# A change to a kernel

A Trainium2 kernel in Tile. Each change is traced through the code before it is run; then its result is given, and at the end why.

## The inputs

From the reference program:

~~~python
kernel_name = 'mk_conv_attn_hybrid_d2_conv_nchw256_60f345'
~~~

The reference program's inputs, by name, type and shape:

~~~text
x: float32 [1, 256, 64, 64]
L0_conv_Wq: float32 [256, 256]
L0_conv_Wk: float32 [256, 256]
L0_conv_Wv: float32 [256, 256]
L0_conv_Wout: float32 [256, 768]
L0_conv_bout: float32 [256]
L1_attn_Wq: float32 [256, 256]
L1_attn_bq: float32 [256]
L1_attn_Wk: float32 [256, 256]
L1_attn_bk: float32 [256]
L1_attn_Wv: float32 [256, 256]
L1_attn_bv: float32 [256]
L1_attn_W1: float32 [256, 256]
L1_attn_b1: float32 [256]
L1_attn_W2: float32 [256, 256]
L1_attn_b2: float32 [256]
L1_attn_g_ln: float32 [256]
L1_attn_beta_ln: float32 [256]
L1_attn_g_lnff: float32 [256]
L1_attn_beta_lnff: float32 [256]
L1_ffn_Wr: float32 [256, 8]
L1_ffn_br: float32 [8]
L1_ffn_W1: float32 [8, 256, 512]
L1_ffn_b1: float32 [8, 512]
L1_ffn_W2: float32 [8, 512, 256]
L1_ffn_b2: float32 [8, 256]
L1_ffn_gamma: float32 [256]
L1_ffn_beta: float32 [256]
~~~

## The kernel

This version passes the check below. Parts that the changes do not touch are left out, as marked.

~~~python
from contextlib import ExitStack
import numpy as np
import concourse.bass as bass
import concourse.tile as tile
from concourse import mybir
from concourse._compat import with_exitstack
from concourse.masks import make_identity
F32 = mybir.dt.float32
BF16 = mybir.dt.bfloat16
I32 = mybir.dt.int32
AF = mybir.ActivationFunctionType
ALU = mybir.AluOpType
AX = mybir.AxisListType
PSUM = bass.MemoryType.PSUM
P = 128
D = 256
DC = D // P
HW = 64
N = HW * HW
NT = N // P
NQ = N // 512
NE = 8
FF = 512
FC = FF // P
HALF = (8, 16, 32)
# ... lines 26 to 28 left out
def window_tables():
    p = np.arange(P)
    spread = np.zeros((32, 2, P), np.float32)
    for r in range(8):
        spread[r, 0] = p // 16 == r
        spread[r, 1] = p % 8 == r
# ... lines 35 to 38 left out
    out = [spread]
    ry = np.arange(8)
    for half in HALF:
        x = np.arange(2 * half + 15) - half + 1
        kx = np.arange(16)[:, None]
        inx = (x - kx >= 1 - half) & (x - kx <= half)
        ky = np.arange(8)[:, None]
        sides = [ky >= ry, np.ones((8, 8), bool), ky < ry]
        if half > 8:
            del sides[1]
        b = np.zeros((32, len(sides), 8, len(x)), np.float32)
        for s, iny in enumerate(sides):
            b[0:8, s] = np.where(iny, 0.0, BLOCKED)[:, :, None]
            b[8:24, s] = np.where(inx, 0.0, BLOCKED)[:, None, :]
        out.append(b)
    for half in HALF[1:]:
        n = half // 8
        b = np.zeros((32, 2, 16 * n, 8), np.float32)
        kx, rx = np.arange(8)[:, None], np.arange(8)[None]
        for s, inx in enumerate((kx >= rx, kx < rx)):
# ... lines 59 to 61 left out
        out.append(b)
    return [np.tile(o.reshape(32, -1), (4, 1)).reshape(P, *o.shape[1:]) for o in out]
def window_masks():
    return window_tables()
def columns(half, kb):
    return max(0, 16 * kb - half + 1), min(HW, 16 * kb + half + 16)
class Part:
    def __init__(self, wi, vertical, tile, side, r0, r1, c0, c1, b0, d0, group):
# ... lines 70 to 76 stand in the diff
        return (
            Part(self.wi, self.vertical, self.tile, self.side, self.r0, at, self.c0, self.c1, self.b0, self.d0, self.group),
            Part(self.wi, self.vertical, self.tile, self.side, at, self.r1, self.c0, self.c1, self.b0, self.d0, self.group),
        )
def packed(parts):
    out, room = [[]], 512
    parts = list(parts)
    while parts:
        part = parts.pop(0)
        if part.size <= room:
            out[-1].append(part)
            room -= part.size
            continue
        rows = room // (part.c1 - part.c0)
        if rows * (part.c1 - part.c0) >= 96:
            first, rest = part.split(rows)
            out[-1].append(first)
            parts.insert(0, rest)
        else:
            parts.insert(0, part)
        out.append([])
        room = 512
    return out
def beside(wi, X):
    n = HALF[wi] // 8
    for side, kX in ((0, X - n), (1, X + n)):
        if not 0 <= kX < 8:
            continue
        c0 = 8 * X + (1 if side and X - n >= 0 else 0)
        for m in range(4):
            lo, hi = max(0, 2 * m - n + 1), min(7, 2 * m + n) + 1
            yield Part(wi, True, (m, kX), side, 8 * lo, 8 * hi, c0, 8 * X + 8,
                       -8 * (2 * m - n + 1), -8 * X, (wi, X))
def above(wi, Y):
    half = HALF[wi]
    n = half // 8
    for side, kY in enumerate((Y - 1, Y, Y + 1) if n == 1 else (Y - n, Y + n)):
        if not 0 <= kY < 8:
            continue
        r0 = 8 * Y + (1 if kY > Y else 0)
        for m in range(4):
            c0, c1 = columns(half, m)
            yield Part(wi, False, (kY, m), side, r0, 8 * Y + 8, c0, c1, -8 * Y, -(16 * m - half + 1), (wi, Y))
@with_exitstack
def conv_attn_hybrid(ctx: ExitStack, tc: tile.TileContext, a, out):
    nc = tc.nc
    const = ctx.enter_context(tc.tile_pool(name="const", bufs=1))
    ident = const.tile([P, P], F32, name="ident")
    make_identity(nc, ident)
# ... lines 126 to 128 left out
    nc.vector.memset(eps5, 1e-5)
    tok = ctx.enter_context(tc.tile_pool(name="tok", bufs=1))
    t = tok.tile([P, NT, D], F32, name="t")
    window_attention(tc, a, t, eps5, ident)
    causal_attention(tc, a, t, ident, eps5, folded(tc, ctx, a, ident))
    experts(tc, a, t, out, ident, ones, eps5)
def window_attention(tc, a, t, eps5, ident):
    nc = tc.nc
# ... lines 137 to 156 stand in the diff
            nc.gpsimd.dma_start(out=s, in_=a[f"mask{i}"])
            tables.append(s)
        spread, biases, sides = tables[0], tables[1:4], [None] + tables[4:6]
        for i in range(NT):
            nc.sync.dma_start(out=t[:, i, :], in_=a["xT"][i * P : (i + 1) * P, :])
        bo = w.tile([P, D], F32, name="l0bo")
        nc.gpsimd.dma_start(out=bo, in_=a["L0_bout"].partition_broadcast(P))
        eps6 = w.tile([P, 1], F32, name="eps6")
        nc.vector.memset(eps6, 1e-6)
        def blocks(m, size, value):
            nc.gpsimd.memset(m, value)
            mv = m.rearrange("p (b s) -> p b s", s=size)
            nc.gpsimd.affine_select(
                out=mv, in_=mv, compare_op=ALU.is_ge, fill=0.0,
                base=0, pattern=[[-size, P // size], [0, size]], channel_multiplier=1,
            )
            nc.gpsimd.affine_select(
                out=mv, in_=mv, compare_op=ALU.is_ge, fill=0.0,
                base=size - 1, pattern=[[size, P // size], [0, size]], channel_multiplier=-1,
            )
        heads = w.tile([P, P], F32, name="heads")
# ... lines 178 to 183 stand in the diff
        spreadh = w.tile([P, P], F32, name="spreadh")
        pt = psum()
        wide = sm.tile([P, 4, 32], F32, name="wide", bufs=1)
        nc.vector.tensor_copy(wide, sums.unsqueeze(1).to_broadcast([P, 4, 32]))
        nc.tensor.transpose(pt[:, 0:P], wide.rearrange("p w j -> p (w j)"), ident)
        nc.vector.tensor_copy(spreadh, pt[:, 0:P])
        norm = []
        for c in range(DC):
            st = sm.tile([P, NQ, 6], F32, name="st")
            for j in range(NQ):
                nc.vector.bn_stats(out=st[:, j, :], in_=raws[j // 2][:, c, (j % 2) * 512 : (j % 2 + 1) * 512])
            mv = sm.tile([P, 2], F32, name="mv")
            nc.vector.bn_aggr(out=mv, in_=st)
            pm = psum()
            nc.tensor.matmul(pm[:, 0:1], lhsT=groups, rhs=mv[:, 0:1], start=True, stop=True)
            gm = w.tile([P, 1], F32, name=f"gm{c}")
            nc.vector.tensor_copy(gm, pm[:, 0:1])
            d2 = sm.tile([P, 1], F32, name="d2")
            nc.vector.tensor_sub(d2, mv[:, 0:1], gm)
            nc.vector.tensor_mul(d2, d2, d2)
            nc.vector.tensor_add(d2, d2, mv[:, 1:2])
            pv = psum()
            nc.tensor.matmul(pv[:, 0:1], lhsT=groups, rhs=d2, start=True, stop=True)
            rs = w.tile([P, 1], F32, name=f"rs{c}")
# ... lines 208 to 221 stand in the diff
    for name in ("Wq", "Wk", "Wv"):
        s = w.tile([P, DC, P], F32, name=f"l0{name}")
        nc.gpsimd.dma_start(out=s, in_=a["L0_" + name].rearrange("(c p) e -> p c e", p=P)[:, :, oc])
        ws.append(s)
    wq, wk, wv = ws
# ... lines 227 to 233 stand in the diff
    ikv = big.tile([P, 9, 9, 32], F32, name="ikv")
    counter = [0]
    def evacuate(dst, src):
        counter[0] += 1
        if counter[0] % 8 in (1, 3, 5, 6, 0):
# ... lines 239 to 557 stand in the diff
    return o
def statistics(nc, pool, src, mv):
    st = pool.tile([P, 6], F32, name="lnst", bufs=4)
    nc.vector.bn_stats(out=st, in_=src)
    nc.vector.bn_aggr(out=mv, in_=st)
def rsqrt(nc, var, eps):
    nc.scalar.activation(var, var, AF.Sqrt, bias=eps)
    nc.vector.reciprocal(var, var)
BIG = NT - 20
def folded(tc, ctx, a, ident):
    nc = tc.nc
    w = ctx.enter_context(tc.tile_pool(name="fold", bufs=1))
# ... lines 570 to 573 left out
    with ExitStack() as tmp:
        s = tmp.enter_context(tc.tile_pool(name="foldsm", bufs=1))
        ps = tmp.enter_context(tc.tile_pool(name="foldps", bufs=2, space=PSUM))
        wT = {}
        for name in ("Wq", "Wk"):
# ... lines 579 to 581 left out
            for e in range(DC):
                pt = ps.tile([P, D], F32, name="pf")
                for c in range(DC):
                    nc.tensor.transpose(pt[:, c * P : (c + 1) * P], src[:, c, e * P : (e + 1) * P], ident)
                nc.vector.tensor_copy(dst[:, e, :], pt)
# ... lines 587 to 593 left out
        for c in range(DC):
            pm = ps.tile([P, D], F32, name="pf")
# ... lines 596 to 617 left out
def causal_attention(tc, a, t, ident, eps5, fold):
    nc = tc.nc
    mm, mb, wvu, bvc = fold
    with ExitStack() as ctx:
        w = ctx.enter_context(tc.tile_pool(name="l1w", bufs=1))
        big = ctx.enter_context(tc.tile_pool(name="l1big", bufs=1))
        sm = ctx.enter_context(tc.tile_pool(name="l1sm", bufs=2))
        ps = ctx.enter_context(tc.tile_pool(name="l1ps", bufs=2, space=PSUM))
# ... lines 626 to 645 left out
        after = w.tile([NT, D + 1], F32, name="after")
        def tokens(g):
# ... lines 648 to 653 left out
            for c in range(DC):
                pt = ps.tile([P, 512], F32, name="pt")
# ... lines 656 to 660 left out
        def values(g):
            for j in range(4 * g, 4 * g + 4):
                pv = ps.tile([P, 512], F32, name="po")
                for c in range(DC):
                    nc.tensor.matmul(pv[:, 0 : D + 1], lhsT=xT[:, c, j * P : (j + 1) * P], rhs=wvu[:, c, :],
                                     start=(c == 0), stop=(c == DC - 1))
                nc.vector.tensor_add(v[:, j, 1:], pv[:, 0 : D + 1], bvc)
        def queries(g):
            qT = sm.tile([P, DC, 512], F32, name="qT", bufs=3)
            for e in range(DC):
                pp = ps.tile([P, 512], F32, name="pm")
# ... lines 672 to 677 left out
            sums = w.tile([P, DC, NT], F32, name="sums")
# ... lines 679 to 684 left out
            pv = ps.tile([P, 512], F32, name="po")
# ... lines 686 to 691 left out
        qTs, atts, ss = {}, {}, {}
# ... lines 693 to 730 left out
                pt = ps.tile([P, 512], F32, name="pt")
# ... lines 732 to 740 left out
            def add(at):
                if at == 0:
                    state["acc"] = ps.tile([P, 512], F32, name="po")
                acc, sT = state["acc"][:, 0 : D + 1], state.pop(at)
                for j, (b, m) in enumerate(groups[at]):
                    rhs = v[:, b // P, 0 : D + 1] if m == P else after
                    nc.tensor.matmul(acc, lhsT=sT[0:m, j * P : (j + 1) * P], rhs=rhs, start=(b == 0), stop=(m != P))
                if at == len(groups) - 1:
                    finish(acc)
            def finish(acc):
                if g not in atts:
                    atts[g] = (sm.tile([P, 4, D], F32, name="att", bufs=3), sm.tile([P, 4, 2], F32, name="mvs", bufs=3), [])
                att, mvs, done = atts[g]
                xn = normalised(nc, sm, t[:, i, :], stats[:, i, 0:1], stats[:, i, 1:2], "xn", 5)
                l = sm.tile([P, 1], F32, name="l")
                nc.vector.reciprocal(l, acc[:, 0:1])
                aj = att[:, i - 4 * g, :]
                nc.vector.scalar_tensor_tensor(aj, acc[:, 1:], l, xn, op0=ALU.mult, op1=ALU.add)
                statistics(nc, sm, aj, mvs[:, i - 4 * g, :])
                done.append(i)
                if len(done) == 4:
                    later.extend(layers(g))
# ... lines 763 to 770 left out
            def first():
                rsqrt(nc, mvs[:, :, 1], eps5)
                for j in range(4):
                    aj = att[:, j, :]
                    nc.vector.tensor_scalar(aj, aj, mvs[:, j, 0:1], mvs[:, j, 1:2], op0=ALU.subtract, op1=ALU.mult)
# ... lines 776 to 778 left out
                    pt = ps.tile([P, 512], F32, name="pt")
# ... lines 780 to 786 left out
                    pp = ps.tile([P, 512], F32, name="pm")
# ... lines 788 to 791 left out
            def last():
                y, hT = att, state["hT"]
                mvy = sm.tile([P, 4, 2], F32, name="mvy")
                for j in range(4):
                    py = ps.tile([P, 512], F32, name="pm")
                    for c in range(DC):
                        nc.tensor.matmul(py[:, 0:D], lhsT=hT[:, c, j * P : (j + 1) * P], rhs=wt["W2"][:, c, :],
                                         start=(c == 0), stop=(c == DC - 1))
                    nc.vector.tensor_add(y[:, j, :], py[:, 0:D], row["b2"])
                    statistics(nc, sm, y[:, j, :], mvy[:, j, :])
                rsqrt(nc, mvy[:, :, 1], eps5)
                for j in range(4):
                    yj, tj = y[:, j, :], t[:, 4 * g + j, :]
                    nc.vector.tensor_scalar(yj, yj, mvy[:, j, 0:1], mvy[:, j, 1:2], op0=ALU.subtract, op1=ALU.mult)
                    nc.gpsimd.tensor_mul(yj, yj, row["g_lnff"])
                    nc.gpsimd.tensor_add(tj, tj, row["beta_lnff"])
                    nc.gpsimd.tensor_add(tj, tj, yj)
            return [first, turn, hidden, last]
        later = []
        with tc.manual_schedule(engines={mybir.EngineType.PE}):
# ... lines 812 to 857 left out
    def rows(name, n=NE):
# ... lines 859 to 865 left out
    before = pool.tile([1, NE, NE], F32, name="before")
# ... lines 867 to 879 left out
        nc.vector.tensor_reduce(m, x, AX.X, ALU.max, negate=True)
        e, s = rows(name + "e", n), rows(name + "s", 1)
        nc.scalar.activation(e, x, AF.Exp, bias=m, accum_out=s)
# ... lines 883 to 907 left out
        for at, what in ((i, ei), (2 + i, rw)):
# ... lines 909 to 930 left out
def experts(tc, a, t, out, ident, ones, eps5):
    nc = tc.nc
    with ExitStack() as ctx:
        w = ctx.enter_context(tc.tile_pool(name="l2w", bufs=1))
        sm = ctx.enter_context(tc.tile_pool(name="l2sm", bufs=2))
        ps = ctx.enter_context(tc.tile_pool(name="l2ps", bufs=2, space=PSUM))
# ... lines 937 to 966 left out
                at = sm.tile([P, 1], F32, name="at")
# ... lines 968 to 1000 left out
                py = ps.tile([P, D], F32, name="py")
# ... lines 1002 to 1047 left out
~~~

## The check

Each version is built for the chip and then run in the instruction-level simulator with its race detector on. The run must end, and the outputs must be finite and agree with the reference within bounds. A version can fail by a data race, a semaphore race, a deadlock, NaN or inf, wrong values, a read of memory that it has not written, or a refusal by the build. The simulator fills memory that was never written with NaN and refuses most reads of bytes that still belong to an earlier tile. Tile gives a tile its slot at its first write; tiles of one tag take their slots in the order in which the code first writes them, while other ready work may be reordered; a deadlock over slots is found when the kernel is built.

## Change 1, to the kernel above

~~~diff
--- before.py
+++ after.py
@@ -70,7 +70,7 @@
         self.wi, self.vertical, self.tile, self.side = wi, vertical, tile, side
         self.r0, self.r1, self.c0, self.c1 = r0, r1, c0, c1
         self.b0, self.d0 = b0, d0
-        self.group = group
+        self.group, self.key = group, (vertical, *group)
         self.size = (r1 - r0) * (c1 - c0)
     def split(self, rows):
         at = self.r0 + rows
@@ -137,20 +137,23 @@
     with ExitStack() as ctx:
         w = ctx.enter_context(tc.tile_pool(name="l0w", bufs=1))
         big = ctx.enter_context(tc.tile_pool(name="l0big", bufs=1))
-        work = ctx.enter_context(tc.tile_pool(name="l0work", bufs=4))
+        work = ctx.enter_context(tc.tile_pool(name="l0work", bufs=3))
         sm = ctx.enter_context(tc.tile_pool(name="l0sm", bufs=2))
         dram = ctx.enter_context(tc.tile_pool(name="l0dram", bufs=1, space=bass.MemoryType.DRAM))
         ps = ctx.enter_context(tc.tile_pool(name="l0ps", bufs=6, space=PSUM))
         po = ctx.enter_context(tc.tile_pool(name="l0po", bufs=2, space=PSUM))
         def psum():
             return ps.tile([P, 512], F32, name="ps", tag="ps")
-        def load(m):
-            raw = work.tile([P, DC, 1024], F32, name="raw", tag="work")
+        def load(m, raw=None):
+            if raw is None:
+                raw = work.tile([P, DC, 1024], F32, name="raw", tag="work")
             xv = a["x"].rearrange("(c p) n -> p c n", p=P)
             for c in range(DC):
                 (nc.sync, nc.scalar)[c].dma_start(out=raw[:, c, :], in_=xv[:, c, m * 1024 : (m + 1) * 1024])
             return raw
-        raws = [load(m) for m in range(4)]
+        vh = big.tile([P, 32, P], F32, name="vh")
+        raws = [load(m) for m in range(3)]
+        raws.append(load(3, vh.rearrange("p j e -> p (j e)")[:, 0:2048].rearrange("p (c n) -> p c n", c=DC)))
         tables = []
         for i, o in enumerate(window_tables()):
             s = w.tile(list(o.shape), BF16, name=f"table{i}")
@@ -178,6 +181,9 @@
         blocks(heads, 32, 1.0)
         groups = w.tile([P, P], F32, name="groups")
         blocks(groups, 8, 0.125)
+        going = w.tile([P, 8, HW + 1], BF16, name="going")
+        nc.vector.memset(going, 1.0)
+        nc.vector.memset(going[:, :, 0:1], 0.0)
         sums = w.tile([P, 32], F32, name="sums")
         nc.vector.memset(sums, 0.0)
         nc.vector.tensor_copy(sums[:, 0:4], heads.rearrange("p (h e) -> p h e", e=32)[:, :, 0])
@@ -208,14 +214,18 @@
             nc.scalar.activation(rs, pv[:, 0:1], AF.Sqrt, bias=eps5)
             nc.vector.reciprocal(rs, rs)
             norm.append((gm, rs))
+        late = []
         for hg in range(2):
             window_heads(tc, a, t, ident, hg, norm, raws if hg == 0 else None, load, psum,
-                         (w, big, work, sm, dram, po), (spread, biases, sides), (heads, sums, spreadh, eps6, bo))
-def window_heads(tc, a, t, ident, hg, norm, raws, load, psum, pools, tables, consts):
+                         (w, big, work, sm, dram, po), (spread, biases, sides),
+                         (heads, sums, spreadh, eps6, bo, going), late, vh if hg == 0 else None)
+        for f in late:
+            f()
+def window_heads(tc, a, t, ident, hg, norm, raws, load, psum, pools, tables, consts, late, vh):
     nc = tc.nc
     w, big, work, sm, dram, po = pools
     spread, biases, sides = tables
-    heads, sums, spreadh, eps6, bo = consts
+    heads, sums, spreadh, eps6, bo, going = consts
     oc = slice(hg * P, (hg + 1) * P)
     hss = [slice(32 * h, 32 * h + 32) for h in range(4)]
     ws = []
@@ -227,7 +237,9 @@
     wo = w.tile([P, 3, D], F32, name="l0wo")
     nc.gpsimd.dma_start(out=wo, in_=a["L0_Wout"].rearrange("(w g p) e -> g p w e", g=2, p=P)[hg])
     q = big.tile([P, HW, HW], F32, name="q")
-    k = big.tile([P, 5, 1024], F32, name="k")
+    k = big.tile([P, 4, 1024], F32, name="k")
+    if raws is None:
+        vh = big.tile([P, 32, P], F32, name="vh")
     vscratch = dram.tile([4, 8, P, P], F32, name="vscratch")
     oscratch = [None] + [dram.tile([8, P, 512], F32, name=f"oscratch{wi}") for wi in (1, 2)]
     ik = big.tile([P, HW + 1, HW + 1], F32, name="ik")
@@ -239,319 +251,328 @@
             nc.scalar.activation(dst, src, AF.Relu)
         else:
             nc.vector.tensor_scalar_max(dst, src, 0.0)
-    class Ring:
-        def __init__(self, v, first, last):
-            self.v, self.first, self.last, self.acc, self.waiting, self.left = v, first, last, {}, None, {}
-        def expect(self, lists):
-            for parts in lists:
-                for part in parts:
-                    self.left[part.group] = self.left.get(part.group, 0) + 1
-        def push(self, parts):
-            got = [psum() for _ in range(4)]
-            at, spots = 0, []
+    accs, left, state, ys, waiting = {}, {}, {}, {}, []
+    def expect(lists):
+        for parts in lists:
             for part in parts:
-                spots.append(slice(at, at + part.size))
-                at += part.size
-            def views(part, spot):
-                rows, cols = slice(part.r0, part.r1), slice(part.c0, part.c1)
-                table = (sides if part.vertical else biases)[part.wi]
-                bias = table[:, part.side, part.r0 + part.b0 : part.r1 + part.b0, part.c0 + part.d0 : part.c1 + part.d0]
-                a_, b_ = part.tile
-                slot, at = (a_, b_) if part.vertical else ((a_ // 2 + 4) % 5, 4 * (a_ % 2) + b_)
-                keys = k[:, slot, at * P : (at + 1) * P]
-                return bias, keys, q[:, rows, cols]
-            for i, (part, spot) in enumerate(zip(parts, spots)):
-                bias, _, _ = views(part, spot)
-                for h, hs in enumerate(hss):
+                left[part.key] = left.get(part.key, 0) + 1
+    def push(parts):
+        got = [psum() for _ in range(4)]
+        at, spots = 0, []
+        for part in parts:
+            spots.append(slice(at, at + part.size))
+            at += part.size
+        for i, (part, spot) in enumerate(zip(parts, spots)):
+            table = (sides if part.vertical else biases)[part.wi]
+            bias = table[:, part.side, part.r0 + part.b0 : part.r1 + part.b0, part.c0 + part.d0 : part.c1 + part.d0]
+            for h, hs in enumerate(hss):
+                nc.tensor.matmul(
+                    got[h][:, spot].rearrange("p (y x) -> p y x", y=part.r1 - part.r0),
+                    lhsT=spread[hs, int(part.vertical), :], rhs=bias[hs],
+                    start=(i == 0), stop=False, skip_group_check=True,
+                )
+        for i, (part, spot) in enumerate(zip(parts, spots)):
+            a_, b_ = part.tile
+            keys = k[:, a_, b_ * P : (b_ + 1) * P] if part.vertical else state["kh"][:, 4 * a_ + b_, :]
+            for h, hs in enumerate(hss):
+                nc.tensor.matmul(
+                    got[h][:, spot].rearrange("p (y x) -> p y x", y=part.r1 - part.r0),
+                    lhsT=keys[hs], rhs=q[hs, part.r0 : part.r1, part.c0 : part.c1],
+                    start=False, stop=(i == len(parts) - 1), skip_group_check=True,
+                )
+        pm = work.tile([P, 4, 512], F32, name="pm", tag="work")
+        for h in range(4):
+            evacuate(pm[:, h, 0:at], got[h][:, 0:at])
+        waiting.append((parts, spots, pm))
+        if len(waiting) > 1:
+            add()
+    def add():
+        parts, spots, pm = waiting.pop(0)
+        for part, spot in zip(parts, spots):
+            group, key = part.group, part.key
+            fresh = key not in accs
+            if fresh:
+                accs[key] = po.tile([P, 512], F32, name="acc")
+                if not part.vertical and part.wi:
+                    inside(group, accs[key])
+                    fresh = False
+            left[key] -= 1
+            a_, b_ = part.tile
+            for h, hs in enumerate(hss):
+                if part.vertical:
+                    out = accs[key].rearrange("p (y x) -> p y x", x=8)[
+                        hs, part.r0 : part.r1, part.c0 % 8 : part.c0 % 8 + part.c1 - part.c0]
+                    v = state["v"][:, 8 * a_ + b_, hs]
+                else:
+                    out = accs[key].rearrange("p (y x) -> p y x", x=HW)[
+                        hs, part.r0 % 8 : part.r0 % 8 + part.r1 - part.r0, part.c0 : part.c1]
+                    v = vh[:, 4 * a_ + b_, hs]
+                nc.tensor.matmul(
+                    out, lhsT=v, rhs=pm[:, h, spot].rearrange("p (y x) -> p y x", y=part.r1 - part.r0),
+                    start=fresh, stop=(left[key] == 0), skip_group_check=True,
+                )
+            if left[key] == 0:
+                (store if part.vertical else finish)(group, accs.pop(key))
+    def store(group, acc):
+        wi, X = group
+        o = two.tile([P, 512], F32, name="ov")
+        nc.scalar.copy(o, acc)
+        nc.sync.dma_start(out=oscratch[wi][X], in_=o)
+    def inside(group, acc):
+        wi, Y = group
+        for X in range(8):
+            for h, hs in enumerate(hss):
+                nc.tensor.matmul(
+                    acc.rearrange("p (y x) -> p y x", x=HW)[hs, :, 8 * X : 8 * X + 8],
+                    lhsT=state["bd"][wi][:, X, h, :], rhs=q[:, 8 * Y : 8 * Y + 8, 8 * X : 8 * X + 8],
+                    start=(X == 0), stop=False, skip_group_check=True,
+                )
+    def finish(group, acc):
+        wi, Y = group
+        o = sm.tile([P, 512], F32, name="y", bufs=4)
+        rn = state["rn"][wi]
+        if wi == 0:
+            nc.vector.tensor_mul(o, acc, rn)
+        else:
+            view = lambda s: s.rearrange("p (y b x) -> p y b x", b=8, x=8)
+            nc.vector.tensor_add(view(o), view(acc), state["ov"][wi].rearrange("p b (y x) -> p y b x", x=8))
+            nc.gpsimd.tensor_mul(o, o, rn)
+        ys[wi, Y] = o
+    def boxes(Y):
+        y0, out = 8 * Y, []
+        for wi, half in enumerate(HALF):
+            if y0 + half >= HW:
+                hi = ik[:, HW : HW + 1, :].to_broadcast([P, 8, HW + 1])
+            else:
+                hi = ik[:, y0 + half : y0 + half + 8, :]
+            rows = sm.tile([P, 8, HW + 1], F32, name="rows", bufs=1)
+            if y0 - half < 0:
+                nc.gpsimd.tensor_copy(rows, hi)
+            else:
+                nc.gpsimd.tensor_sub(rows, hi, ik[:, y0 - half : y0 - half + 8, :])
+            box = sm.tile([P, 8, HW], F32, name="box", bufs=3)
+            nc.gpsimd.tensor_copy(box[:, :, 0:half], rows[:, :, half : 2 * half])
+            if half < 32:
+                nc.gpsimd.tensor_sub(
+                    box[:, :, half : HW - half], rows[:, :, 2 * half : HW], rows[:, :, 0 : HW - 2 * half]
+                )
+            nc.gpsimd.tensor_sub(
+                box[:, :, HW - half :],
+                rows[:, :, HW : HW + 1].to_broadcast([P, 8, half]),
+                rows[:, :, HW - 2 * half : HW - half],
+            )
+            nc.gpsimd.tensor_mul(box, box, q[:, y0 : y0 + 8, :])
+            out.append(box)
+        return out
+    def norms(boxed):
+        pn = psum()
+        for wi, box in enumerate(boxed):
+            nc.tensor.matmul(pn[32 * wi : 32 * wi + 32, :], lhsT=sums, rhs=box.rearrange("p y x -> p (y x)"),
+                             start=True, stop=True, skip_group_check=True)
+        r = sm.tile([96, 512], F32, name="r", bufs=1)
+        nc.scalar.activation(r, pn[0:96, :], AF.Identity, bias=eps6[0:96, :])
+        for j in range(4):
+            nc.vector.reciprocal(r[:, j * P : (j + 1) * P], r[:, j * P : (j + 1) * P])
+        return r
+    def spread_norms(r):
+        rns = []
+        for wi in range(3):
+            pn = psum()
+            nc.tensor.matmul(pn, lhsT=spreadh[32 * wi : 32 * wi + 32, :], rhs=r[32 * wi : 32 * wi + 32, :],
+                             start=True, stop=True)
+            rn = state["h"].tile([P, 512], F32, name=f"rn{wi}")
+            nc.scalar.copy(rn, pn)
+            rns.append(rn)
+        return rns
+    def states(Y):
+        out = [None]
+        for wi in (1, 2):
+            n = HALF[wi] // 8
+            rows = state["h"].tile([P, 9, 32], F32, name="srows")
+            nc.vector.tensor_sub(rows, ikv[:, min(8, Y + n), :, :], ikv[:, max(0, Y - n + 1), :, :])
+            st = state["h"].tile([P, 8, 32], F32, name="st8")
+            if n == 2:
+                nc.vector.tensor_copy(st[:, 0, :], rows[:, 2, :])
+                nc.vector.tensor_sub(st[:, 1:7, :], rows[:, 3:9, :], rows[:, 0:6, :])
+                nc.vector.tensor_sub(st[:, 7, :], rows[:, 8, :], rows[:, 6, :])
+            else:
+                nc.vector.tensor_copy(st[:, 0:4, :], rows[:, 4:8, :])
+                nc.vector.tensor_sub(st[:, 4:8, :], rows[:, 8:9, :].to_broadcast([P, 4, 32]), rows[:, 1:5, :])
+            bd = state["h"].tile([P, 8, 4, 32], F32, name=f"bd{wi}")
+            for h in range(4):
+                nc.scalar.activation(bd[:, :, h, :], st, AF.Copy, scale=heads[:, 32 * h : 32 * h + 1])
+            out.append(bd)
+        return out
+    def convolve(Y):
+        for j in range(2):
+            pt = psum()
+            for i in range(2):
+                for n, wi in enumerate((2, 1, 0)):
                     nc.tensor.matmul(
-                        got[h][:, spot].rearrange("p (y x) -> p y x", y=part.r1 - part.r0),
-                        lhsT=spread[hs, int(part.vertical), :], rhs=bias[hs],
-                        start=(i == 0), stop=False, skip_group_check=True,
+                        pt[:, i * D : (i + 1) * D], lhsT=ys[wi, Y][:, (2 * j + i) * P : (2 * j + i + 1) * P],
+                        rhs=wo[:, n, :], start=(n == 0), stop=(n == 2),
                     )
-            for i, (part, spot) in enumerate(zip(parts, spots)):
-                _, keys, queries = views(part, spot)
-                for h, hs in enumerate(hss):
-                    nc.tensor.matmul(
-                        got[h][:, spot].rearrange("p (y x) -> p y x", y=part.r1 - part.r0),
-                        lhsT=keys[hs], rhs=queries[hs],
-                        start=False, stop=(i == len(parts) - 1), skip_group_check=True,
+            td = t[:, 4 * Y + 2 * j : 4 * Y + 2 * j + 2, :]
+            nc.vector.tensor_add(td, td, pt.rearrange("p (i d) -> p i d", i=2))
+    def project(g, m):
+        for w_ in (wk, wq):
+            for b in range(2):
+                pp = psum()
+                for c in range(DC):
+                    nc.tensor.matmul(pp, lhsT=w_[:, c, :], rhs=g[:, c, 512 * b : 512 * b + 512],
+                                     start=(c == 0), stop=(c == DC - 1))
+                if w_ is wk:
+                    nc.scalar.activation(k[:, m, 512 * b : 512 * b + 512], pp, AF.Sigmoid)
+                else:
+                    nc.scalar.activation(
+                        q[:, 16 * m : 16 * m + 16, 32 * b : 32 * b + 32].rearrange("p y (b x) -> p b y x", x=8),
+                        pp.rearrange("p (b y x) -> p b y x", y=16, x=8), AF.Sigmoid)
+        rows = ik[:, 1 + 16 * m : 17 + 16 * m, :]
+        nc.gpsimd.tensor_copy(rows[:, :, 1:].rearrange("p y (b x) -> p b y x", x=8),
+                              k[:, m, :].rearrange("p (b y x) -> p b y x", y=16, x=8))
+        for s in range(2):
+            flat = rows[:, 8 * s : 8 * s + 8, :].rearrange("p y x -> p (y x)")
+            nc.vector.tensor_tensor_scan(flat, going.rearrange("p y x -> p (y x)"), flat, 0.0, ALU.mult, ALU.add)
+    def values(g, m):
+        v = state["v"]
+        ss = sm.tile([P, 8, 4], F32, name="ss")
+        for b in range(2):
+            pv = psum()
+            for j in range(4):
+                X = 4 * b + j
+                for c in range(DC):
+                    nc.tensor.matmul(pv[:, j * P : (j + 1) * P], lhsT=g[:, c, X * P : (X + 1) * P],
+                                     rhs=wv[:, c, :], start=(c == 0), stop=(c == DC - 1))
+            ts = slice(8 * m + 4 * b, 8 * m + 4 * b + 4)
+            nc.scalar.copy(v[:, ts, :], pv.rearrange("p (j e) -> p j e", j=4))
+            sq = sm.tile([P, 4, P], F32, name="sq", tag="box", bufs=3)
+            nc.gpsimd.tensor_mul(sq, v[:, ts, :], v[:, ts, :])
+            nc.vector.tensor_reduce(
+                ss[:, 4 * b : 4 * b + 4, :].rearrange("p j h -> p (j h)"),
+                sq.rearrange("p j (h e) -> p (j h) e", e=32), AX.X, ALU.add,
+            )
+        nc.scalar.activation(ss, ss, AF.Sqrt)
+        nc.vector.tensor_scalar_max(ss, ss, 1e-12)
+        nc.vector.reciprocal(ss, ss)
+        vg = v[:, 8 * m : 8 * m + 8, :].rearrange("p j (h e) -> p (j h) e", e=32)
+        nc.vector.tensor_mul(vg, vg, ss.rearrange("p j h -> p (j h)").unsqueeze(2).to_broadcast([P, 32, 32]))
+        nc.sync.dma_start(out=vscratch[m].rearrange("b p e -> p b e"), in_=v[:, 8 * m : 8 * m + 8, :])
+    def fetch(m):
+        for Y in (2 * m, 2 * m + 1):
+            for b in range(2):
+                for y in range(8):
+                    nc.sync.dma_start(
+                        out=vh[16 * y + 8 * b : 16 * y + 8 * b + 8, 4 * Y : 4 * Y + 4, :],
+                        in_=vscratch[m].rearrange("(m b) (s y x) e -> b s y x m e", b=2, s=2, y=8)[b, Y % 2, y],
                     )
-            pm = work.tile([P, 4, 512], F32, name="pm", tag="work")
-            for h in range(4):
-                evacuate(pm[:, h, 0:at], got[h][:, 0:at])
-            waiting, self.waiting = self.waiting, (parts, spots, pm)
-            if waiting:
-                self.add(*waiting)
-        def flush(self):
-            if self.waiting:
-                self.add(*self.waiting)
-            self.waiting = None
-        def add(self, parts, spots, pm):
-            for part, spot in zip(parts, spots):
-                fresh = part.group not in self.acc
-                if fresh:
-                    self.acc[part.group] = po.tile([P, 512], F32, name="acc")
-                    fresh = not self.first(part.group, self.acc[part.group])
-                self.left[part.group] -= 1
-                acc = self.acc[part.group]
-                a_, b_ = part.tile
-                for h, hs in enumerate(hss):
-                    if part.vertical:
-                        out = acc.rearrange("p (y x) -> p y x", x=8)[
-                            hs, part.r0 : part.r1, part.c0 % 8 : part.c0 % 8 + part.c1 - part.c0]
-                        v = self.v[:, 8 * a_ + b_, hs]
-                    else:
-                        out = acc.rearrange("p (y x) -> p y x", x=HW)[
-                            hs, part.r0 % 8 : part.r0 % 8 + part.r1 - part.r0, part.c0 : part.c1]
-                        v = self.v[:, 4 * a_ + b_, hs]
-                    nc.tensor.matmul(
-                        out, lhsT=v,
-                        rhs=pm[:, h, spot].rearrange("p (y x) -> p y x", y=part.r1 - part.r0),
-                        start=fresh, stop=(self.left[part.group] == 0), skip_group_check=True,
-                    )
-                if self.left[part.group] == 0:
-                    self.last(part.group, self.acc.pop(part.group))
-    with ExitStack() as ctx:
-        once = ctx.enter_context(tc.tile_pool(name="l0v", bufs=1))
-        two = ctx.enter_context(tc.tile_pool(name="l0v2", bufs=2))
-        v = once.tile([P, 32, P], F32, name="v")
-        ss = once.tile([P, 32, 4], F32, name="ss")
-        with tc.manual_schedule(engines={mybir.EngineType.PE}):
-            for m in range(4):
-                raw = raws[m] if raws else load(m)
-                g = two.tile([P, DC, 1024], F32, name="g")
-                for c in range(DC):
-                    gm, rs = norm[c]
-                    for s in range(2):
-                        for b in range(2):
-                            nc.vector.tensor_scalar(
-                                g[:, c, :].rearrange("p (j b s y x) -> p s b j y x", j=4, b=2, s=2, y=8)[:, s, b],
-                                raw[:, c, :].rearrange("p (s j y b x) -> p s b j y x", s=2, j=4, y=8, b=2)[:, s, b],
-                                gm, rs, op0=ALU.subtract, op1=ALU.mult,
-                            )
-                for w_ in (wk, wq):
-                    for b in range(2):
-                        pp = psum()
-                        for c in range(DC):
-                            nc.tensor.matmul(pp, lhsT=w_[:, c, :], rhs=g[:, c, 512 * b : 512 * b + 512],
-                                             start=(c == 0), stop=(c == DC - 1))
-                        if w_ is wk:
-                            nc.scalar.activation(k[:, m, 512 * b : 512 * b + 512], pp, AF.Sigmoid)
-                        else:
-                            nc.scalar.activation(
-                                q[:, 16 * m : 16 * m + 16, 32 * b : 32 * b + 32].rearrange("p y (b x) -> p b y x", x=8),
-                                pp.rearrange("p (b y x) -> p b y x", y=16, x=8), AF.Sigmoid)
-                nc.gpsimd.tensor_copy(ik[:, 1 + 16 * m : 17 + 16 * m, 1:].rearrange("p y (b x) -> p b y x", x=8),
-                                      k[:, m, :].rearrange("p (b y x) -> p b y x", y=16, x=8))
-                for b in range(2):
-                    pv = psum()
-                    for j in range(4):
-                        X = 4 * b + j
-                        for c in range(DC):
-                            nc.tensor.matmul(pv[:, j * P : (j + 1) * P], lhsT=g[:, c, X * P : (X + 1) * P],
-                                             rhs=wv[:, c, :], start=(c == 0), stop=(c == DC - 1))
-                    ts = slice(8 * m + 4 * b, 8 * m + 4 * b + 4)
-                    nc.scalar.copy(v[:, ts, :], pv.rearrange("p (j e) -> p j e", j=4))
-                    sq = sm.tile([P, 4, P], F32, name="sq", tag="box")
-                    nc.gpsimd.tensor_mul(sq, v[:, ts, :], v[:, ts, :])
-                    nc.vector.tensor_reduce(
-                        ss[:, ts, :].rearrange("p j h -> p (j h)"),
-                        sq.rearrange("p j (h e) -> p (j h) e", e=32), AX.X, ALU.add,
-                    )
-            ssf = ss.rearrange("p j h -> p (j h)")
-            nc.scalar.activation(ssf, ssf, AF.Sqrt)
-            nc.vector.tensor_scalar_max(ssf, ssf, 1e-12)
-            nc.vector.reciprocal(ssf, ssf)
-            for m in range(4):
-                for b in range(2):
-                    ts = slice(8 * m + 4 * b, 8 * m + 4 * b + 4)
-                    vg = v[:, ts, :].rearrange("p j (h e) -> p (j h) e", e=32)
-                    rg = ss[:, ts, :].rearrange("p j h -> p (j h)")
-                    nc.vector.tensor_mul(vg, vg, rg.unsqueeze(2).to_broadcast([P, 16, 32]))
-                nc.sync.dma_start(out=vscratch[m].rearrange("b p e -> p b e"), in_=v[:, 8 * m : 8 * m + 8, :])
+    def turned(m):
+        kp = work.tile([P, 8, P], F32, name="kp", tag="work")
+        for b in range(2):
+            pk = psum()
+            for j in range(4):
+                X = 4 * b + j
+                nc.tensor.transpose(pk[:, j * P : (j + 1) * P], k[:, m, X * P : (X + 1) * P], ident)
+            (nc.scalar.copy, nc.vector.tensor_copy)[b](
+                kp[:, 4 * b : 4 * b + 4, :], pk.rearrange("p (j e) -> p j e", j=4))
+        return kp
+    def block_sums(kp, m):
+        halves = [psum() for _ in range(2)]
+        for X in range(8):
+            for s in range(2):
+                px = slice(64 * s, 64 * s + 64)
+                for hs in hss:
+                    nc.tensor.matmul(halves[s][hs, 32 * X : 32 * X + 32], lhsT=kp[px, X, hs],
+                                     rhs=state["v"][px, 8 * m + X, hs], start=True, stop=True, skip_group_check=True)
+        for s in range(2):
+            (nc.scalar.copy, nc.vector.tensor_copy)[s](
+                ikv[:, 1 + 2 * m + s, 1:, :], halves[s][:, 0:256].rearrange("p (b e) -> p b e", e=32))
+    with tc.manual_schedule(engines={mybir.EngineType.PE}), ExitStack() as keys:
+        with ExitStack() as vctx:
+            once = vctx.enter_context(tc.tile_pool(name="l0v", bufs=1, side="right", reuse_waits="tile"))
+            two = vctx.enter_context(tc.tile_pool(name="l0v2", bufs=2, side="right", reuse_waits="tile"))
+            state["v"] = once.tile([P, 32, P], F32, name="v")
+            nc.gpsimd.memset(ik[:, 0, :], 0.0)
+            nc.gpsimd.memset(ik[:, 1:, 0:1], 0.0)
             nc.gpsimd.memset(ikv[:, 0, :, :], 0.0)
             nc.gpsimd.memset(ikv[:, 1:, 0, :], 0.0)
+            with ExitStack() as gctx:
+                gp = gctx.enter_context(tc.tile_pool(name="l0g", bufs=2, reuse_waits="tile"))
+                for m in range(4):
+                    raw = raws[m] if raws else load(m)
+                    g = gp.tile([P, DC, 1024], F32, name="g")
+                    for c in range(DC):
+                        gm, rs = norm[c]
+                        for s in range(2):
+                            for b in range(2):
+                                nc.vector.tensor_scalar(
+                                    g[:, c, :].rearrange("p (j b s y x) -> p s b j y x", j=4, b=2, s=2, y=8)[:, s, b],
+                                    raw[:, c, :].rearrange("p (s j y b x) -> p s b j y x", s=2, j=4, y=8, b=2)[:, s, b],
+                                    gm, rs, op0=ALU.subtract, op1=ALU.mult,
+                                )
+                    project(g, m)
+                    values(g, m)
+                    if m == 0:
+                        while late:
+                            late.pop(0)()
+                    if m:
+                        block_sums(kp, m - 1)
+                    kp = turned(m)
             for m in range(4):
-                kp = work.tile([P, 8, P], F32, name="kp", tag="work")
-                for b in range(2):
-                    pk = psum()
-                    for j in range(4):
-                        X = 4 * b + j
-                        nc.tensor.transpose(pk[:, j * P : (j + 1) * P],
-                                            k[:, m, X * P : (X + 1) * P], ident)
-                    (nc.scalar.copy, nc.vector.tensor_copy)[b](
-                        kp[:, 4 * b : 4 * b + 4, :], pk.rearrange("p (j e) -> p j e", j=4))
-                halves = [psum() for _ in range(2)]
-                for X in range(8):
-                    for s in range(2):
-                        px = slice(64 * s, 64 * s + 64)
-                        for hs in hss:
-                            nc.tensor.matmul(halves[s][hs, 32 * X : 32 * X + 32], lhsT=kp[px, X, hs],
-                                             rhs=v[px, 8 * m + X, hs], start=True, stop=True, skip_group_check=True)
-                for s in range(2):
-                    (nc.scalar.copy, nc.vector.tensor_copy)[s](
-                        ikv[:, 1 + 2 * m + s, 1:, :], halves[s][:, 0:256].rearrange("p (b e) -> p b e", e=32))
+                fetch(m)
+            kh = state["kh"] = keys.enter_context(tc.tile_pool(name="l0kh", bufs=1, reuse_waits="tile")).tile(
+                [P, 32, P], F32, name="kh")
+            lists = packed(part for X in range(8) for wi in (1, 2) for part in beside(wi, X))
+            expect(lists)
+            push(lists[0])
+            block_sums(kp, 3)
             for i in range(2, 9):
                 nc.gpsimd.tensor_add(ikv[:, 1:, i, :], ikv[:, 1:, i, :], ikv[:, 1:, i - 1, :])
             for i in range(2, 9):
                 nc.gpsimd.tensor_add(ikv[:, i, :, :], ikv[:, i, :, :], ikv[:, i - 1, :, :])
-            nc.gpsimd.memset(ik[:, 0, :], 0.0)
-            nc.gpsimd.memset(ik[:, 1:, 0:1], 0.0)
             for i in range(2, HW + 1):
                 nc.gpsimd.tensor_add(ik[:, i, 1:], ik[:, i, 1:], ik[:, i - 1, 1:])
-            for i in range(2, HW + 1):
-                nc.gpsimd.tensor_add(ik[:, 1:, i : i + 1], ik[:, 1:, i : i + 1], ik[:, 1:, i - 1 : i])
-            def store(group, acc):
-                wi, X = group
-                o = two.tile([P, 512], F32, name="ov")
-                nc.scalar.copy(o, acc)
-                nc.sync.dma_start(out=oscratch[wi][X], in_=o)
-            ring = Ring(v, lambda group, acc: False, store)
-            lists = packed(part for X in range(8) for wi in (1, 2) for part in beside(wi, X))
-            ring.expect(lists)
-            for parts in lists:
-                ring.push(parts)
-            ring.flush()
+            boxed = boxes(0)
             for m in range(4):
                 for s in range(2):
                     for b in range(2):
-                        (nc.vector.tensor_copy, nc.scalar.copy)[b](
-                            k[:, (m + 4) % 5, :].rearrange("p (s j y b x) -> p s b j y x", s=2, j=4, y=8, b=2)[:, s, b],
+                        nc.gpsimd.tensor_copy(
+                            kh[:, 8 * m : 8 * m + 8, :].rearrange(
+                                "p (s j) (y b x) -> p s b j y x", s=2, y=8, b=2)[:, s, b],
                             k[:, m, :].rearrange("p (j b s y x) -> p s b j y x", j=4, b=2, s=2, y=8)[:, s, b],
                         )
-    with ExitStack() as ctx:
-        once = ctx.enter_context(tc.tile_pool(name="l0h", bufs=1))
-        two = ctx.enter_context(tc.tile_pool(name="l0h2", bufs=2))
-        v = once.tile([P, 32, P], F32, name="vh")
+            for i, parts in enumerate(lists[1:]):
+                push(parts)
+                if i == len(lists) - 4:
+                    r = norms(boxed)
+            lists = [packed(part for wi in range(3) for part in above(wi, Y)) for Y in range(8)]
+            for each in lists:
+                expect(each)
+            push(lists[0][0])
+        h = state["h"] = keys.enter_context(tc.tile_pool(name="l0h", bufs=1, side="right", reuse_waits="tile"))
         for Y in range(8):
-            for b in range(2):
-                for y in range(8):
-                    nc.sync.dma_start(
-                        out=v[16 * y + 8 * b : 16 * y + 8 * b + 8, 4 * Y : 4 * Y + 4, :],
-                        in_=vscratch[Y // 2].rearrange("(m b) (s y x) e -> b s y x m e", b=2, s=2, y=8)[b, Y % 2, y],
-                    )
-        def norms(Y):
-            y0 = 8 * Y
-            pn = psum()
-            for wi, half in enumerate(HALF):
-                if y0 + half >= HW:
-                    hi = ik[:, HW : HW + 1, :].to_broadcast([P, 8, HW + 1])
-                else:
-                    hi = ik[:, y0 + half : y0 + half + 8, :]
-                rows = sm.tile([P, 8, HW + 1], F32, name="rows", bufs=1)
-                if y0 - half < 0:
-                    nc.gpsimd.tensor_copy(rows, hi)
-                else:
-                    nc.gpsimd.tensor_sub(rows, hi, ik[:, y0 - half : y0 - half + 8, :])
-                box = sm.tile([P, 8, HW], F32, name="box", tag="box")
-                nc.gpsimd.tensor_copy(box[:, :, 0:half], rows[:, :, half : 2 * half])
-                if half < 32:
-                    nc.gpsimd.tensor_sub(
-                        box[:, :, half : HW - half], rows[:, :, 2 * half : HW], rows[:, :, 0 : HW - 2 * half]
-                    )
-                nc.gpsimd.tensor_sub(
-                    box[:, :, HW - half :],
-                    rows[:, :, HW : HW + 1].to_broadcast([P, 8, half]),
-                    rows[:, :, HW - 2 * half : HW - half],
-                )
-                nc.gpsimd.tensor_mul(box, box, q[:, y0 : y0 + 8, :])
-                nc.tensor.matmul(pn[32 * wi : 32 * wi + 32, :], lhsT=sums, rhs=box.rearrange("p y x -> p (y x)"),
-                                 start=True, stop=True, skip_group_check=True)
-            r = sm.tile([96, 512], F32, name="r", bufs=1)
-            nc.scalar.activation(r, pn[0:96, :], AF.Identity, bias=eps6[0:96, :])
-            nc.vector.reciprocal(r, r)
-            return r
-        def spread_norms(r):
-            rns = []
-            for wi in range(3):
-                pn = psum()
-                nc.tensor.matmul(pn, lhsT=spreadh[32 * wi : 32 * wi + 32, :], rhs=r[32 * wi : 32 * wi + 32, :],
-                                 start=True, stop=True)
-                rn = two.tile([P, 512], F32, name=f"rn{wi}", bufs=1)
-                nc.scalar.copy(rn, pn)
-                rns.append(rn)
-            return rns
-        def states(Y):
-            out = [None]
+            if Y < 7:
+                boxed = boxes(Y + 1)
+            if hg == 0:
+                td = t[:, 4 * Y : 4 * Y + 4, :]
+                nc.gpsimd.tensor_add(td, td, bo.unsqueeze(1).to_broadcast([P, 4, D]))
+            ov = [None]
             for wi in (1, 2):
-                n = HALF[wi] // 8
-                rows = two.tile([P, 9, 32], F32, name="srows", bufs=1)
-                nc.vector.tensor_sub(rows, ikv[:, min(8, Y + n), :, :], ikv[:, max(0, Y - n + 1), :, :])
-                st = two.tile([P, 8, 32], F32, name="st8", bufs=1)
-                if n == 2:
-                    nc.vector.tensor_copy(st[:, 0, :], rows[:, 2, :])
-                    nc.vector.tensor_sub(st[:, 1:7, :], rows[:, 3:9, :], rows[:, 0:6, :])
-                    nc.vector.tensor_sub(st[:, 7, :], rows[:, 8, :], rows[:, 6, :])
-                else:
-                    nc.vector.tensor_copy(st[:, 0:4, :], rows[:, 4:8, :])
-                    nc.vector.tensor_sub(st[:, 4:8, :], rows[:, 8:9, :].to_broadcast([P, 4, 32]), rows[:, 1:5, :])
-                bd = two.tile([P, 8, 4, 32], F32, name=f"bd{wi}", bufs=1)
-                for h, hs in enumerate(hss):
-                    nc.vector.tensor_mul(
-                        bd[:, :, h, :], st, heads[:, hs].unsqueeze(1).to_broadcast([P, 8, 32]))
-                out.append(bd)
-            return out
-        state = {}
-        def first(group, acc):
-            wi, Y = group
-            if wi == 0:
-                return False
-            for X in range(8):
-                for h, hs in enumerate(hss):
-                    nc.tensor.matmul(
-                        acc.rearrange("p (y x) -> p y x", x=HW)[hs, :, 8 * X : 8 * X + 8],
-                        lhsT=state["bd"][wi][:, X, h, :], rhs=q[:, 8 * Y : 8 * Y + 8, 8 * X : 8 * X + 8],
-                        start=(X == 0), stop=False, skip_group_check=True,
-                    )
-            return True
-        ys = {}
-        def last(group, acc):
-            wi, Y = group
-            o = two.tile([P, 512], F32, name=f"y{wi}")
-            rn = state["rn"][wi]
-            if wi == 0:
-                nc.vector.tensor_mul(o, acc, rn)
-            else:
-                view = lambda s: s.rearrange("p (y b x) -> p y b x", b=8, x=8)
-                nc.vector.tensor_add(view(o), view(acc), state["ov"][wi].rearrange("p b (y x) -> p y b x", x=8))
-                nc.gpsimd.tensor_mul(o, o, rn)
-            ys[wi, Y] = o
-        def out(Y):
-            for j in range(2):
-                pt = psum()
-                for i in range(2):
-                    for n, wi in enumerate((2, 1, 0)):
-                        nc.tensor.matmul(
-                            pt[:, i * D : (i + 1) * D], lhsT=ys[wi, Y][:, (2 * j + i) * P : (2 * j + i + 1) * P],
-                            rhs=wo[:, n, :], start=(n == 0), stop=(n == 2),
-                        )
-                td = t[:, 4 * Y + 2 * j : 4 * Y + 2 * j + 2, :]
-                nc.vector.tensor_add(td, td, pt.rearrange("p (i d) -> p i d", i=2))
-        with tc.manual_schedule(engines={mybir.EngineType.PE}):
-            ring = Ring(v, first, last)
-            r = norms(0)
-            for Y in range(8):
-                if hg == 0:
-                    td = t[:, 4 * Y : 4 * Y + 4, :]
-                    nc.gpsimd.tensor_add(td, td, bo.unsqueeze(1).to_broadcast([P, 4, D]))
-                ov = [None]
-                for wi in (1, 2):
-                    o = two.tile([P, 8, HW], F32, name=f"ov{wi}", bufs=1)
-                    nc.sync.dma_start(out=o, in_=oscratch[wi].rearrange("b p (y x) -> y p b x", x=HW)[Y])
-                    ov.append(o)
-                bd = states(Y)
-                lists = packed(part for wi in range(3) for part in above(wi, Y))
-                ring.expect(lists)
-                for i, parts in enumerate(lists):
-                    ring.push(parts)
-                    if i == 0:
-                        state.update(bd=bd, ov=ov, rn=spread_norms(r))
-                    if i == 3 and Y:
-                        out(Y - 1)
-                    if i == len(lists) - 5 and Y < 7:
-                        r = norms(Y + 1)
-            ring.flush()
-            out(7)
+                o = h.tile([P, 8, HW], F32, name=f"ov{wi}")
+                nc.sync.dma_start(out=o, in_=oscratch[wi].rearrange("b p (y x) -> y p b x", x=HW)[Y])
+                ov.append(o)
+            bd = states(Y)
+            for i, parts in enumerate(lists[Y]):
+                if (Y, i) != (0, 0):
+                    push(parts)
+                if i == 1:
+                    state.update(bd=bd, ov=ov, rn=spread_norms(r))
+                if i == 3 and Y:
+                    convolve(Y - 1)
+                if i == len(lists[Y]) - 3 and Y < 7:
+                    r = norms(boxed)
+        while waiting:
+            add()
+    late.append(lambda: convolve(7))
 def normalised(nc, pool, src, mean, rstd, name, bufs=None):
     o = pool.tile([P, D], F32, name=name, bufs=bufs)
     nc.vector.tensor_scalar(o, src, mean, rstd, op0=ALU.subtract, op1=ALU.mult)
~~~

### Trace

1. The hunks in order.
   - `Part` gains `key=(vertical, *group)`.
   - `work` goes from 4 to 3 buffers; the fourth raw load lands in `vh` (pool `big`).
   - `going` (BF16, [P,8,65]) is added to `l0w`.
   - A `late` list defers `convolve(7)`, and `wo`/`ys` stay live with it.
   - `k` shrinks to 4 slots. `Ring` becomes closures `expect/push/add/store/inside/finish`.
   - `ik`'s x prefix becomes a scan. `values` normalises per m with a small `ss`. `vh` is fetched early.
   - `kh` gets its own pool `l0kh`. `l0v`, `l0v2`, `l0h` use the right side, and they and `l0g` use `reuse_waits="tile"`.
   - `boxes` is split from `norms`; `y` has 4 buffers; `bd` is made on ScalarE.

2. Does SBUF still fit? The total is near the limit, so bytes, rounded up to 32.
   - `l0w`: tables 512+1504+1504+2528+1024+2048 = 9120; bo 1024, eps6 32, heads and groups 1024, going 1056, sums 128, spreadh 512, gm/rs 128, three weights 3072, wo 3072. Sum 19168.
   - `big`: vh, q, k 49152; ik 16928; ikv 10368. Sum 76448.
   - `work`: 3×8192 = 24576.
   - `sm`: wide 512, st 384, mv/d2 128, ss 256, rows 2080, box 6144, r 2048, y 8192. Sum 19744.
   - Largest phase: kh 16384 plus `l0h` (ov 4096, rn 6144, srows 1152, st8 1024, bd 8192 = 20608) = 36992. The g phase is 16384+20480 = 36864.
   - `t`, ident, eps5 and a [P,P] `ones`: about 33824.
   
   Total 210752, against about 208 KiB, the usable size in the Trainium skill's SBUF page. About 2 KB remains; `ones` is in left-out lines, and is counted here as [P,P]. PSUM: 6+2 = 8 banks, unchanged.

3. `raws[3]` in `vh`: `[:, 0:2048]` viewed as `(c n)` gives [P,2,1024]. `bn_stats` and m=3's `tensor_scalar` read it; `fetch` runs after the m loop and overwrites the same tile, so the write-after-read is tracked. Does `fetch` cover all of `vh`? Partitions `16*y+8*b` for y 0..7, b 0..1 give 128; columns 4Y..4Y+3 for Y 0..7 give 32. Each DMA is [8,4,128] on both sides. For hg=1, `vh = big.tile` takes the same tag once hg 0's readers finish.

4. `work` with 3 slots. hg 0: raw0..2 fill them; kp0 takes raw0's after g0. hg 1 order is raw0, kp0, raw1, kp1; at m, kp(m-1), raw(m) and kp(m) need three at most, and `block_sums(kp, m - 1)` precedes `turned(m)`. In the push phase kp3 and pm0 are live, then `block_sums(kp, 3)` frees kp3; afterwards at most two pm tiles wait. No cycle.

5. The scan. `rows[:, :, 1:]` gets k; column 0 is zeroed by `nc.gpsimd.memset(ik[:, 1:, 0:1], 0.0)`, traced earlier. With `going` 0 at x=0, state becomes 0·old+0 = 0; x=1..64 accumulate. Eight rows of 65 are contiguous, 520 elements on each operand. Output and `data1` are FP32 and coincide exactly; both inputs start at partition 0. The y prefix follows later on columns 1:, and the two prefixes commute. `boxes` reads the same integral image as before.

6. `values`: `ss[:, 4b:4b+4]` is filled for both b before Sqrt, the clamp and the reciprocal; `vg` has 32×32 elements, `ss` 32. The normalised `v` goes to `vscratch[m]`, and `block_sums(kp, m-1)` comes after it. Same arithmetic.

7. `kh`: source `(j b s y x)`, destination `(s j) (y b x)` at 8m. Tile a_=2m+s, b_=j gives 4a_+b_ = 8m+4s+j. Matches the lookup in `push`. Vertical parts still read `k`, now never rewritten in place.

8. Is `state` right when `add` lags one list? `push(lists[0][0])` sits inside `vctx` and adds the last beside list, so `state["v"]` and `two` are done before the pools close. For Y=1, `push(lists[1][0])` adds Y=0's last list using Y=0's `ov` and `rn`; `push(lists[1][1])` adds list 0, wi=0 only, with at least 1635 elements in the group, so neither `inside` nor `finish` runs. Then `i == 1` updates the state, before list 1 is added. `while waiting: add()` ends Y=7. The key separates (True,1,Y) from (False,1,Y), so `left` and `accs` do not mix at the overlap.

9. Accumulation: `inside` starts X=0 per head, in four different quadrants, then later parts have `fresh=False`. For wi=0 and vertical groups the first part has start on each quadrant. Groups are contiguous in the lists, so two accumulators suffice.

10. `y` with 4 buffers: before `convolve(Y-1)` at i=3, lists 0..2 of Y are added. Wi=0 has 2507 elements inside, 1744 at Y=7; both exceed 3×512, so no finish is due. Three tiles held, one free. At Y=7 all three wait for hg 1.

11. Can `late` deadlock on `l0wo` (one buffer)? hg 1's `wo` DMA is traced before hg 0's `convolve(7)`, which reads the old `wo`. The DMA waits for that release. On PE, `convolve(7)` follows `project(g, 0)` and `values(g, 0)`, which need wk, wq, wv but not the new `wo`; other GpSimd work may be scheduled ahead of the DMA. The new `wo` is first read in `convolve(0)` of hg 1. hg 1's `y` tiles come much later. No cycle. The last `convolve(7)` runs with pools `w` and `sm` still open.

12. Pool reuse: `kh` over `l0g` and `l0h` over `l0v`: all older accessors are traced before the new first writes, and `reuse_waits="tile"` names waits on the old tiles; its implementation is not printed. Exits are LIFO: `l0h` after `l0kh` in `keys`, `vctx` on the other side.

13. `boxes(Y+1)` needs three `box` slots; `norms(boxed)` for Y ran one Y earlier, and `sq` tiles are freed by the reduce. `r` is read at i=1 and rewritten at `len-3`, at least 5. Slices of the reciprocal cover 512.

14. `bd`: `heads[:, 32h]` is 1 exactly on partitions of block h, so the per-partition scale equals the old mask. The ScalarE page allows a [128,1] scale pointer; `Copy`'s own operand handling is not detailed there. GpSimd operands are all in SBUF.

15. Weighing: no fault found. The riskiest accesses are hg 0's `wo` read late, closed by PE's order `values(g, m)` then `late.pop(0)()` with no need of the new `wo`, and the reused pool regions, closed by `reuse_waits="tile"`. A pass is expected, with residual risk in space and pool reuse.

Verdict before the run: it passes the check (chance of passing: 79 in 100).

### Result

The version passed the check. It also gave the right result on a Trainium2 chip.

## Why change 1 passed

A near version produced NaN or inf:

~~~text
NonfiniteError: oscratch2_231 has 8192 nan elements, 12.5%
~~~

From that version to this one:

~~~diff
--- before.py
+++ after.py
@@ -71,5 +71,5 @@
         self.r0, self.r1, self.c0, self.c1 = r0, r1, c0, c1
         self.b0, self.d0 = b0, d0
-        self.group = group
+        self.group, self.key = group, (vertical, *group)
         self.size = (r1 - r0) * (c1 - c0)
     def split(self, rows):
@@ -256,5 +256,5 @@
         for parts in lists:
             for part in parts:
-                left[part.group] = left.get(part.group, 0) + 1
+                left[part.key] = left.get(part.key, 0) + 1
     def push(parts):
         got = [psum() for _ in range(4)]
@@ -290,28 +290,28 @@
         parts, spots, pm = waiting.pop(0)
         for part, spot in zip(parts, spots):
-            group = part.group
-            fresh = group not in accs
+            group, key = part.group, part.key
+            fresh = key not in accs
             if fresh:
-                accs[group] = po.tile([P, 512], F32, name="acc")
+                accs[key] = po.tile([P, 512], F32, name="acc")
                 if not part.vertical and part.wi:
-                    inside(group, accs[group])
+                    inside(group, accs[key])
                     fresh = False
-            left[group] -= 1
+            left[key] -= 1
             a_, b_ = part.tile
             for h, hs in enumerate(hss):
                 if part.vertical:
-                    out = accs[group].rearrange("p (y x) -> p y x", x=8)[
+                    out = accs[key].rearrange("p (y x) -> p y x", x=8)[
                         hs, part.r0 : part.r1, part.c0 % 8 : part.c0 % 8 + part.c1 - part.c0]
                     v = state["v"][:, 8 * a_ + b_, hs]
                 else:
-                    out = accs[group].rearrange("p (y x) -> p y x", x=HW)[
+                    out = accs[key].rearrange("p (y x) -> p y x", x=HW)[
                         hs, part.r0 % 8 : part.r0 % 8 + part.r1 - part.r0, part.c0 : part.c1]
                     v = vh[:, 4 * a_ + b_, hs]
                 nc.tensor.matmul(
                     out, lhsT=v, rhs=pm[:, h, spot].rearrange("p (y x) -> p y x", y=part.r1 - part.r0),
-                    start=fresh, stop=(left[group] == 0), skip_group_check=True,
+                    start=fresh, stop=(left[key] == 0), skip_group_check=True,
                 )
-            if left[group] == 0:
-                (store if part.vertical else finish)(group, accs.pop(group))
+            if left[key] == 0:
+                (store if part.vertical else finish)(group, accs.pop(key))
     def store(group, acc):
         wi, X = group
@@ -458,4 +458,5 @@
         nc.vector.tensor_mul(vg, vg, ss.rearrange("p j h -> p (j h)").unsqueeze(2).to_broadcast([P, 32, 32]))
         nc.sync.dma_start(out=vscratch[m].rearrange("b p e -> p b e"), in_=v[:, 8 * m : 8 * m + 8, :])
+    def fetch(m):
         for Y in (2 * m, 2 * m + 1):
             for b in range(2):
@@ -517,4 +518,6 @@
                         block_sums(kp, m - 1)
                     kp = turned(m)
+            for m in range(4):
+                fetch(m)
             kh = state["kh"] = keys.enter_context(tc.tile_pool(name="l0kh", bufs=1, reuse_waits="tile")).tile(
                 [P, 32, P], F32, name="kh")
~~~

The easiest place to break is the overlap of the two passes. One beside list still sits in `waiting` when `expect(each)` has already counted every above part. The beside lists end with group (2, 7), whose only source is kX = 3. Its parts hold 320 + 448 + 448 + 320 = 1536 elements, so the last list, at most 512, is all (2, 7). `self.key = group, (vertical, *group)` keeps its count apart from the above group (2, 7).

In the near version both count under `left[part.group]`. The late `add()` then finds `left[group]` above zero, so `store` is not called and `oscratch[2][7]` is never written. Each read of `oscratch[2]` takes 128·8·64 = 65536 elements; one missing block is 128·64 = 8192, the 12.5% of the message. That the block is 7 is derived, as the message does not name it. (1, 7) had already reached zero, which fits `oscratch2` alone being named.

The near version also fetched inside `values`: for hg 0, m = 0 and 1 would overwrite `vh[:, 0:16]`, where `raws[3]` waits for m = 3. That predicts wrong finite values (not run alone); the loop of `fetch(m)` after the m loop prevents it.

The trace in hindsight. The forecast was right. Step 8 decided it: "The key separates (True,1,Y) from (False,1,Y)" names the very line, though its example uses window 1 where the live collision is window 2, group 7. Step 3's "`fetch` runs after the m loop" closes the other fault of the near version. Recounted: 210752 bytes, about 2,100 spare; 2507, 1744 and 1635 elements; at least 9 lists per Y, so `r` is rewritten at index 6 or later, within step 13's bound of 5. Step 12 rested on the unprinted `reuse_waits`, step 2 on an unseen `ones`, step 11 partly on how GpSimd work is scheduled, and step 14 on `Copy` with a pointer scale; the pass settles these for this build and run.

To carry over. When two passes share a countdown dictionary and one list lags across the boundary, check that the second pass's counts cannot land on a key the first has not yet brought to zero. When a tile lends its bytes to another load, check that its own first fill comes after the last read of that load.
